# A change to a kernel

A Trainium2 kernel in raw Bass. Each change is traced through the code before it is run; then its result is given, and at the end why.

## The inputs

From the reference program:

~~~python
kernel_name = 'mk_decoder_postln_d1_seqx_r4_f02ba1'
~~~

The reference program's inputs, by name, type and shape:

~~~text
x: float32 [16, 256, 256]
ctx_1024: float32 [16, 256, 256]
itok_BxSx2_0_63: int32 [16, 256, 2]
L0_attn_qkv_weight: float32 [768, 256]
L0_attn_proj_weight: float32 [256, 256]
L0_attn_proj_bias: float32 [256]
L0_xattn_Wq: float32 [256, 256]
L0_xattn_Wk: float32 [256, 256]
L0_xattn_Wv: float32 [256, 256]
L0_xattn_Wo: float32 [256, 256]
L0_xattn_bo: float32 [256]
L0_ffn_U1: float32 [256, 64]
L0_ffn_V1: float32 [64, 1024]
L0_ffn_b1: float32 [1024]
L0_ffn_U2: float32 [1024, 64]
L0_ffn_V2: float32 [64, 256]
L0_ffn_b2: float32 [256]
~~~

## The kernel

This version passes the check below. Parts that the changes do not touch are left out, as marked.

~~~python
from contextlib import ExitStack
import numpy as np
import concourse.bass as bass
from concourse import mybir
F32 = mybir.dt.float32
F32R = mybir.dt.float32r
F16 = mybir.dt.float16
I32 = mybir.dt.int32
U32 = mybir.dt.uint32
ALU = mybir.AluOpType
ACT = mybir.ActivationFunctionType
AX = mybir.AxisListType
P = 128
B, T, C = 16, 256, 256
TT = T // P
CC = C // P
# ... lines 17 to 20 left out
TR = P // 2
SR = PR + D2
NB = 3
HEADS = [8 * c + 2 * e + 4 * s + f for c in range(CC) for e in range(2) for s in range(2) for f in range(2)]
NQ = 8
HC = 4
HP = 32
VW = P + G1
R, F = 64, 1024
FB = 512
NFB = B * T // FB
NF = F // P
SCALE = float(D2) ** -0.5
# ... lines 34 to 44 left out
def wait(eng, sem, value):
    if not isinstance(value, int) or value > 0:
        eng.wait_ge(sem, value)
def build(nc, a):
    ctx = ExitStack()
    with ctx:
# ... lines 51 to 64 left out
        w_o2 = parts("w_o2", [P, CC, C])
# ... lines 66 to 80 left out
        probs = sb("probs", [P, 4, HC, T])
# ... lines 82 to 111 left out
        x1b = sb("x1b", [P, NB, TT, C])
# ... lines 113 to 120 left out
        k_blk = [sb(f"k_blk{i}", [P, HC, 2, T], F16) for i in range(NB)]
# ... lines 122 to 128 left out
        att_fm = parts("att_fm", [P, CC, T])
        att_raw = sb("att_raw", [P, CC, T])
        y2 = sb("y2", [P, TT, C])
# ... lines 132 to 142 left out
        y3 = x_fm
        st3 = sb("st3", [P, 2, TT, 6])
        mv3 = sb("mv3", [P, 2, TT, 2])
# ... lines 146 to 149 left out
        SC = [pb(f"SC{i}", [P, HC, T]) for i in range(2)]
        FR = [pb(f"FR{i}", [P, 512]) for i in range(2)]
        BK = [pb(f"BK{i}", [P, 512]) for i in range(2)]
# ... lines 153 to 163 left out
        s_k_placed = [[sem(f"s_k_placed{i}_{e}") for e in range(2)] for i in range(NB)]
        s_k_const = sem("s_k_const")
        s_q_placed = [sem(f"s_q_placed{i}") for i in range(NB)]
# ... lines 167 to 182 left out
        s_s1_mm, s_shift_mm, s_s2_mm, s_pv_mm = map(sem, ("s_s1_mm", "s_shift_mm", "s_s2_mm", "s_pv_mm"))
# ... lines 184 to 188 left out
        s_max, s_shift_ev, s_exp = map(sem, ("s_max", "s_shift_ev", "s_exp"))
        s_pvc_ev, s_pvd_ev = sem("s_pvc_ev"), sem("s_pvd_ev")
        s_att_ev, s_attt_ev, s_wo_ev, s_x2t_ev, s_p_ev = map(
            sem, ("s_att_ev", "s_attt_ev", "s_wo_ev", "s_x2t_ev", "s_p_ev"))
        s_gelu, s_qf_ev, s_y3 = map(sem, ("s_gelu", "s_qf_ev", "s_y3"))
# ... lines 194 to 201 left out
        s_st3, s_mv3, s_ve3 = sem("s_st3"), sem("s_mv3"), sem("s_ve3")
# ... lines 203 to 206 left out
        def wait_apart(eng, sem, value):
            wait(eng, sem, value)
            eng.sem_inc(s_apart, 1)
# ... lines 210 to 213 left out
        LAST = B - 1
# ... lines 215 to 226 left out
        SA, SB = SC
# ... lines 228 to 231 left out
        def _(sp):
            def load_x_fm(m):
                wait(sp, s_xs, m - 1)
                sp.dma_start(x_fm[:, m % 2], a["x_fm"][m]).then_inc(s_x_fm[m % 2], 16)
            def load_x_tm(m):
                wait(sp, s_proj_ev, m - 1)
                sp.dma_start(x_tm[:, m % 2], a["x_tm"][m]).then_inc(s_x_tm[m % 2], 16)
            def load_c(m):
                wait(sp, s_cs, m - 1)
                sp.dma_start(c_fm[:, m % 2], a["c_fm"][m]).then_inc(s_c_fm[m % 2], 16)
            def place_k(n):
                sp.wait_ge(s_k_rope, n + 1)
                wait(sp, s_s2_mm, NQ * (n - 2))
                for e in range(2):
                    for s in range(2):
                        for f in range(2):
                            src, dst = PR * (e + 2 * s) + D2 * f, TR * s + D2 * f
                            sp.dma_start(
                                k_blk[n % NB][dst:dst + D2].rearrange("p (c e) f t -> p c e f t", e=2)[:, :, e, f],
                                k_rope[src:src + D2]).then_inc(s_k_placed[n % NB][e], 16)
            def place_q(n):
                sp.wait_ge(s_q_rope, n + 1)
                grp = q_grp[n % NB][:].rearrange("p (c e) t -> p e c t", e=2)
                for s in range(2):
                    src, dst = TR * s + PR, TR * s
                    sp.dma_start(grp[dst:dst + PR, 1], grp[src:src + PR, 0]).then_inc(s_q_placed[n % NB], 16)
            def stage_in(k, dst, name):
                sp.dma_start(dst, a[name]).then_inc(s_stage[k], 16)
            for c in range(2):
                sp.dma_start(pos[64 * c:64 * c + 64], a["pos"][c].unsqueeze(0).broadcast_to([4, B, T])
                             ).then_inc(s_pos, 16)
            load_x_fm(0)
            for c in range(CC):
                sp.dma_start(split[KV1 + c][0], a["w_kv1"][:, 2 * C * c:2 * C * (c + 1)]).then_inc(s_stage[KV1 + c], 16)
            stage_in(Q1, split[Q1][0], "w_q1")
            stage_in(P1, split[P1][0], "w_p1")
            sp.dma_start(vk_mask[:], a["vk_mask"]).then_inc(s_early_const, 16)
            load_x_fm(1)
            sp.dma_start(ident[:], a["ident"]).then_inc(s_early_const, 16)
# ... lines 271 to 274 left out
            sp.wait_ge(s_k_zeros, NB)
            for i in range(NB):
                for s in range(2):
                    sp.dma_start(k_blk[i][TR * s + PR:TR * (s + 1)].rearrange("p g f t -> p (g f t)"),
                                 a["shift_rows"]).then_inc(s_k_const, 16)
            sp.wait_ge(s_tab, 1)
            for half_, what in ((0, 0), (1, 0)):
                for c in range(2):
                    sp.dma_start(a["rope"][0, c, half_].rearrange("f (b t) -> (f b) t", b=B),
                                 tab[64 * c:64 * c + 64, what]).then_inc(s_tab_out, 16)
            sp.wait_ge(s_tab, 3)
            for half_, what in ((0, 2), (1, 1)):
                for c in range(2):
                    sp.dma_start(a["rope"][1, c, half_].rearrange("f (b t) -> (f b) t", b=B),
                                 tab[64 * c:64 * c + 64, what]).then_inc(s_tab_out, 16)
            sp.wait_ge(s_tab_out, 16 * 8)
            def tables_in(lo, hi, done):
                for i, dst in enumerate((cos_t, sin_t)):
                    sp.dma_start(dst[:, lo:hi], a["rope"][i].rearrange("c h f n -> (c h f) n")[:, lo:hi].unsqueeze(0)
# ... lines 294 to 297 left out
            def keep(q):
                sp.wait_ge(s_x2b, q + 1)
                sp.dma_start(a["x2"][q], x2b[:, q % 2]).then_inc(s_x2_out[q % 2], 16)
            sp.dma_start(b_o2[:], a["b_o2"].unsqueeze(0).broadcast_to([P, C])).then_inc(s_b_o2, 16)
            load_x_fm(2)
            stage_in(O2, split[O2][0], "w_o2")
# ... lines 304 to 311 left out
            for k in range(2):
                sp.dma_start(w_u1[:, :, R * k:R * k + R], a["w_u1"]).then_inc(s_w_rest, 16)
            for dst, name in ((w_u2, "w_u2"), (b_ff1, "b_ff1")):
                sp.dma_start(dst[:], a[name]).then_inc(s_w_rest, 16)
            place_k(1)
            sp.dma_start(b_ff2[:], a["b_ff2"].unsqueeze(0).broadcast_to([P, C])).then_inc(s_b_ff2, 16)
# ... lines 318 to 320 left out
            for b in range(B):
# ... lines 322 to 331 left out
                if b % 2 == 0 and on(b + 4):
                    tables_of_pair(b // 2 + 1)
                if on(b + 4):
                    load_x_tm(b + 4)
            def fetch(i, h):
                sp.dma_start(x2_blk[:, h], a["x2"][bass.ds(2 * i + h, 1)].rearrange("o p t c -> (o p) t c")
                             ).then_inc(s_x2_in[h], 16)
# ... lines 339 to 345 stand in the diff
                    sp.dma_start(a["out"][bass.ds(2 * i + h, 1)].rearrange("o p t c -> (o p) t c"),
                                 y_out[:, h]).then_inc(s_out[h], 16)
            sp.wait_ge(s_proj_ev, B)
            for h in range(2):
                sp.wait_ge(s_x2_out[h], 16)
                fetch(0, h)
            keep(LAST - 1)
            keep(LAST)
            for h in range(2):
                sp.wait_ge(s_x2_out[h], 16 * (B // 2))
            with sp.Fori(0, NFB - 1) as i:
                ffn_block(i)
            ffn_block(NFB - 1, more=False)
            for h in range(2):
                sp.wait_ge(s_out[h], 16 * NFB)
        @block.gpsimd
        def _(pool):
            def split_in(m, src, dst, loaded, used, s_hi, s_lo):
                pool.wait_ge(loaded[m % 2], 16 * (m // 2 + 1))
                for done, count in used:
                    wait(pool, done, count)
                hi, lo, x = flat(dst[0][:]), flat(dst[1][:]), flat(src[:, m % 2])
                pool.tensor_scalar(hi, x, 1.0, 0.0, ALU.mult, ALU.add).then_inc(s_hi, 1)
# ... lines 369 to 374 left out
            def residual_bias(m):
# ... lines 376 to 378 left out
                pool.tensor_tensor(x_tm[:, m % 2], x_tm[:, m % 2], b_p1[:].unsqueeze(1).broadcast_to([P, TT, C]),
                                   ALU.add).then_inc(s_xb, 1)
            def rope_k(n):
# ... lines 382 to 390 left out
                if n >= 1:
                    for e in range(2):
                        pool.wait_ge(s_k_placed[(n - 1) % NB][e], 16 * N_K_DMA * ((n - 1) // NB + 1))
                pool.wait_ge(s_k_part, 2 * n + 2)
                pool.tensor_tensor(k_rope[:], k_cos[:], k_sin[:], ALU.add).then_inc(s_k_rope, 1)
            def rope_q(n):
# ... lines 397 to 401 left out
                wait(pool, s_s2_mm, NQ * (n - 2))
                pool.wait_ge(s_q_part, 2 * n + 2)
                pool.tensor_tensor(q_grp[n % NB][:].rearrange("p (c e) t -> p e c t", e=2)[:, 0], q_cos[:], q_sin[:],
                                   ALU.add).then_inc(s_q_rope, 1)
            def att_scale(p):
                pool.wait_ge(s_rden2, p + 1)
                out = flat(lin_tm[:]).rearrange("p (q b u d) -> p q b u d", q=2, b=T // HP, u=2)
                for half in range(2):
                    part = slice(2 * half, 2 * half + 2)
                    pool.tensor_tensor(out[:, :, :, half], o_tok[:, part, :, 0:D2],
                                       rden2[:, part].unsqueeze(3).broadcast_to([P, 2, T // HP, D2]), ALU.mult
                                       ).then_inc(s_att_ev, 1)
            def att_lo(p):
                pool.wait_ge(s_att_hi, p + 1)
                pool.wait_ge(s_att_raw, p + 1)
                pool.tensor_tensor(flat(att_fm[1][:]), flat(att_raw[:]), flat(att_fm[0][:]).bitcast(F32), ALU.subtract
                                   ).then_inc(s_attt_ev, 1)
# ... lines 419 to 425 left out
            def residual2(n):
# ... lines 427 to 429 left out
                wait(pool, s_wo_ev, n - 2)
                pool.tensor_tensor(x1b[:, n % NB], x1_tm[:], b_o2[:].unsqueeze(1).broadcast_to([P, TT, C]),
                                   ALU.add).then_inc(s_x1b, 1)
            def norm2(q):
                pool.wait_ge(s_ve2, 2 * q + 2)
                pool.tensor_tensor(rs2[:], ve2[:], minus_half[:], ALU.pow).then_inc(s_rs2, 1)
                pool.wait_ge(s_rs2, q + 1)
                wait(pool, s_x2t_mm, q)
                for t in range(TT):
                    pool.tensor_scalar(x2_tm[:, t], y2[:, t], nm2[:, t:t + 1], rs2[:, t:t + 1],
                                       ALU.add, ALU.mult).then_inc(s_x2, 1)
            def keep_x2(q):
                pool.wait_ge(s_x2, 2 * q + 2)
                if q == 0:
                    pool.wait_ge(s_b_ff2, 16)
                wait(pool, s_x2_out[q % 2], 16 * (q // 2))
                pool.tensor_tensor(x2b[:, q % 2], x2_tm[:],
                                   b_ff2[:].unsqueeze(1).broadcast_to([P, TT, C]), ALU.add).then_inc(s_x2b, 1)
            def step(b):
                n, m, p, q = b + 2, b + 3, b - 1, b - 2
                if on(q):
                    norm2(q)
# ... lines 452 to 455 left out
                if on(p):
                    att_scale(p)
                if on(n):
                    rope_k(n)
                if on(p):
                    att_lo(p)
                if on(m):
                    residual_bias(m)
                if on(q):
                    keep_x2(q)
# ... lines 466 to 473 left out
            for i in range(NB):
                pool.memset(k_blk[i][:].bitcast(F32), 0.0).then_inc(s_k_zeros, 1)
            for i in range(NB):
# ... lines 477 to 493 left out
            rope_k(1)
            split_c(2)
            rstd1(1)
            weights_lo(O2, s_qo_lo)
            split_x(3)
            residual2(1)
# ... lines 500 to 511 stand in the diff
                for h in range(2):
                    pool.wait_ge(s_ve3, 4 * i + 2 * h + 2)
                    pool.tensor_tensor(rs3[:, h], ve3[:, h], minus_half[:], ALU.pow).then_inc(s_rs3, 1)
                    wait_apart(pool, s_rs3, 2 * i + h + 1)
                    if not isinstance(i, int) or i > 0:
                        wait_apart(pool, s_out[h], 16 * i)
                    for t in range(TT):
                        pool.tensor_scalar(y_out[:, h, t], y3[:, h, t], nm3[:, h, t:t + 1], rs3[:, h, t:t + 1],
                                           ALU.add, ALU.mult).then_inc(s_y, 1)
            norm3(0)
            with pool.Fori(1, NFB) as i:
                norm3(i)
        @block.scalar
        def _(act):
# ... lines 526 to 540 left out
            act.activation(tab[:, 2], red[:, 0], ACT.Sin, scale=-1.0).then_inc(s_tab, 1)
            act.wait_ge(s_ones, 1)
            def ev_q1(m):
                act.wait_ge(s_q1_mm, m + 1)
                act.activation(q1_fm[:].rearrange("p c t -> p (c t)"), BK[0][:], ACT.Relu).then_inc(s_q1_ev, 1)
# ... lines 546 to 549 left out
            def ev_v2(n, src=BK[0]):
                if n == 0:
                    act.wait_ge(s_v_ones, NB)
                act.wait_ge(s_v2_mm, n + 1)
                act.activation(v_aug[n % NB][:, :, :, 0:D2],
                               src[:].rearrange("p (t h d) -> p t h d", t=TT, h=H2),
                               ACT.Copy).then_inc(s_v2_ev, 1)
            def ev_k2(n, src=FR[0]):
                act.wait_ge(s_k2_mm, n + 1)
                wait(act, s_k_rope, n)
                act.activation(flat(k16[:]), src[:], ACT.Copy).then_inc(s_k2_ev, 1)
            def ev_q2(n, src=FR[0]):
                act.wait_ge(s_q2_mm, n + 1)
                wait(act, s_q_rope, n)
                act.activation(flat(q16[:]), src[:], ACT.Copy).then_inc(s_q2_ev, 1)
            def ev_shift(b):
                act.wait_ge(s_shift_mm, b + 1)
                act.activation(q_grp[b % NB][TR + PR:P], shift_t16[TR + PR:P].unsqueeze(1).broadcast_to([PR, HC, T]),
                               ACT.Copy).then_inc(s_shift_ev, 1)
# ... lines 569 to 571 left out
            def norm1(n):
                act.wait_ge(s_mr1, n + 1)
                wait(act, s_x1b, n)
                for t in range(TT):
                    act.activation(x1_tm[:, t], y1[:, t], ACT.Identity, bias=mr1[:, t:t + 1],
                                   scale=rs1[:, t:t + 1]).then_inc(s_x1, 1)
            def ev_att(p):
                act.wait_ge(s_att_raw, p + 1)
                wait(act, s_wo_mm, p)
                act.activation(flat(att_fm[0][:]), flat(att_raw[:]), ACT.Copy).then_inc(s_att_hi, 1)
# ... lines 582 to 584 left out
            def ev_x2t(q):
                act.wait_ge(s_x2t_mm, q + 1)
                act.activation(x2_fm[:].rearrange("p c t -> p (c t)"), FR[1][:], ACT.Copy).then_inc(s_x2t_ev, 1)
            def ev_p(q):
                act.wait_ge(s_p_mm, q + 1)
                wait(act, s_p_ev, q)
                act.activation(p_hi[R:P], FR[1][R:P, 0:T], ACT.Copy).then_inc(s_p_hi, 1)
                act.activation(p_fm[0:R, q * T:(q + 1) * T], FR[1][0:R, 0:T], ACT.Copy).then_inc(s_p_hi, 1)
            def exp_chunk(b, j):
                if b == 0 and j == 0:
                    act.wait_ge(s_tab_out, 16 * 8)
                    act.wait_ge(s_w_lo, N_DVE_LO)
                    act.wait_ge(s_qo_lo, 2)
                    act.wait_ge(s_ff_lo, 2)
                act.wait_ge(s_s2_mm, NQ * b + j + 1)
                wait(act, s_pv_mm, NQ * b + j - 3)
                act.activation(probs[:, j % 4], SB[:], ACT.Exp, scale=SCALE).then_inc(s_exp, 1)
            def step(b):
                n, m, p, q = b + 2, b + 3, b - 1, b - 2
                if on(p):
                    exp_chunk(p, 7)
                if on(b):
                    ev_shift(b)
                if on(m):
                    ev_kv1(m, 0, FR[1])
                    ev_q1(m)
                if on(b):
                    exp_chunk(b, 0)
                if on(m):
                    ev_kv1(m, 1, FR[0])
                if on(b):
                    exp_chunk(b, 1)
# ... lines 617 to 620 left out
                if on(b):
                    exp_chunk(b, 2)
                if on(n):
                    ev_x1(n)
                if on(b):
                    exp_chunk(b, 3)
                if on(p):
                    ev_att(p)
                if on(q):
                    ev_x2t(q)
                if on(n):
                    ev_q2(n)
                if on(q):
                    ev_p(q)
                if on(b):
                    exp_chunk(b, 4)
                if on(b):
                    exp_chunk(b, 5)
# ... lines 639 to 642 left out
                if on(b):
                    exp_chunk(b, 6)
# ... lines 645 to 662 left out
            act.preload_act_table(ACT.Exp)
            ev_kv1(2, 0, BK[1])
            ev_kv1(2, 1, FR[1])
            weights_hi(V1)
            ev_q1(2)
            norm1(1)
            weights_hi(DD2)
# ... lines 670 to 678 stand in the diff
                act.wait_ge(s_h_mm, NF * i + f + 1)
                act.activation(gel[:, f % 4], SC[f % 4 // 2][:].rearrange("p h t -> p (h t)")[
                    :, FB * (f % 2):FB * (f % 2) + FB], ACT.Gelu_apprx_tanh,
                    bias=b_ff1[:, f:f + 1]).then_inc(s_gelu, 1)
# ... lines 683 to 701 stand in the diff
            ev_qf(NFB - 1)
        @block.vector
        def _(dve):
            dve.memset(shift16[:].bitcast(F32), 0.0).then_inc(s_zeros, 1)
            for i in range(NB):
                dve.memset(q_grp[i][:].bitcast(F32), 0.0).then_inc(s_q_zeros, 1)
            dve.wait_ge(s_pos, 16 * 3)
# ... lines 709 to 712 left out
            for k, quarter in enumerate((0.0, 0.25)):
                ins = dve.tensor_scalar(turns[:, k], ang[:], 1.0 / TWO_PI, quarter, ALU.mult, ALU.add)
            ins.then_inc(s_ang, 1)
            dve.wait_ge(s_ang, 3)
            dve.tensor_scalar(turns[:], turns[:], MAGIC, -MAGIC, ALU.add, ALU.add).then_inc(s_ang, 1)
            dve.wait_ge(s_ang, 4)
            dve.scalar_tensor_tensor(red[:], turns[:], -PI_A, ang[:].unsqueeze(1).broadcast_to([P, 2, T]),
                                     ALU.mult, ALU.add).then_inc(s_ang, 1)
            dve.wait_ge(s_ang, 5)
            dve.scalar_tensor_tensor(red[:], turns[:], -PI_B, red[:], ALU.mult, ALU.add).then_inc(s_ang, 1)
# ... lines 723 to 728 left out
            dve.scalar_tensor_tensor(red[:], turns[:], -PI_C, red[:], ALU.mult, ALU.add).then_inc(s_ang, 1)
# ... lines 730 to 732 left out
            dve.tensor_scalar(red[:, 1], red[:, 1], HALF_PI, None, ALU.add).then_inc(s_red, 1)
# ... lines 734 to 743 left out
            def lin(n, src=FR):
                den = [src[t][:, 0:CC * VW].rearrange("p (c e) -> p c e", c=CC) for t in range(TT)]
                for t in range(TT):
                    dve.wait_ge(s_lin_mm, 2 * n + t + 1)
                    dve.tensor_scalar(den1[:, t], den[t][:, :, P:VW], DEN_EPS, None, ALU.add).then_inc(s_lin_den, 1)
# ... lines 749 to 764 left out
            def rope_k_first():
# ... lines 766 to 771 left out
                dve.tensor_tensor(k_rope[:], k_cos[:], k_sin[:], ALU.add).then_inc(s_k_rope, 1)
# ... lines 773 to 775 left out
            def rope_q(n):
                q_halves(n)
                if n == 0:
                    dve.wait_ge(s_q_zeros, NB)
# ... lines 780 to 783 left out
            def rope_q_sum(n):
                wait(dve, s_s2_mm, NQ * (n - 2))
                dve.wait_ge(s_q_part, 2 * n + 2)
                dve.tensor_tensor(q_grp[n % NB][:].rearrange("p (c e) t -> p e c t", e=2)[:, 0], q_cos[:], q_sin[:],
                                  ALU.add).then_inc(s_q_rope, 1)
# ... lines 789 to 792 left out
            def add1(n, src=FR[1]):
                dve.wait_ge(s_proj_mm, n + 1)
                dve.wait_ge(s_xb, n + 1)
                wait(dve, s_x1, 2 * n)
                dve.tensor_tensor(y1[:], src[:].rearrange("p (t c) -> p t c", t=TT), x_tm[:, n % 2], ALU.add
                                  ).then_inc(s_proj_ev, 1)
            def stats(y, ready, st, s_st, mv, s_mv, base):
                dve.wait_ge(*ready)
                for t in range(TT):
                    dve.bn_stats(st[:, t], y[:, t]).then_inc(s_st, 1)
                for t in range(TT):
                    wait_apart(dve, s_st, base + t + 1)
                    dve.bn_aggr(mv[:, t], st[:, t]).then_inc(s_mv, 1)
                dve.wait_ge(s_mv, base + TT)
            def stats1(n):
                stats(y1, (s_proj_ev, n + 1), st1, s_st1, mv1, s_mv1, 2 * n)
                dve.tensor_scalar(ve1[:], mv1[:, :, 1], LN_EPS, None, ALU.add).then_inc(s_ve1, 1)
# ... lines 810 to 814 left out
            def ev_p(p):
                dve.wait_ge(s_p_hi, 2 * p + 2)
                dve.tensor_tensor(p_fm[R:P, p * T:(p + 1) * T], FR[1][R:P, 0:T], p_hi[R:P].bitcast(F32),
                                  ALU.subtract).then_inc(s_p_ev, 1)
            def row_max(b, c, src=SA):
                t, q = c % TT, S1_GROUPS[c // TT]
                dve.wait_ge(s_s1_mm, NQ * b + c + 1)
                dve.tensor_reduce(nmax[:, t, :, 2 * q:2 * q + 2], src[:].rearrange("p (s f) t -> p s f t", s=2),
                                  AX.X, ALU.max, negate=True).then_inc(s_max, 1)
            def shift(b):
                dve.wait_ge(s_max, NQ * b + NQ)
# ... lines 826 to 828 left out
                out = shift16[:].rearrange("p t (u z h) -> p (t u) z h", u=2, z=NQ)
                dve.tensor_scalar(out[:, :, 6], src, 1.0 / MAX_UNIT, None, ALU.mult).then_inc(s_shift_part, 1)
                dve.wait_ge(s_shift_part, 2 * b + 2)
                dve.scalar_tensor_tensor(out[:, :, 7], out[:, :, 6], -MAX_UNIT, src,
                                         ALU.mult, ALU.add).then_inc(s_shift, 1)
            def ev_shift(b):
                dve.wait_ge(s_shift_mm, b + 1)
                dve.tensor_copy(q_grp[b % NB][PR:2 * PR], shift_t16[PR:2 * PR].unsqueeze(1).broadcast_to([PR, HC, T])
                                ).then_inc(s_shift_ev, 1)
            def turn_pv(b, half):
                dve.wait_ge(s_pv_mm, NQ * b + NQ // 2 * (half + 1))
                dve.transpose(o_tok[:, 2 * half:2 * half + 2].rearrange("p q b r -> p (q b r)"), BK[half][:]
                              ).then_inc((s_pvc_ev, s_pvd_ev)[half], 1)
            def att_norm(p):
                dve.wait_ge(s_pvc_ev, p + 1)
                dve.wait_ge(s_pvd_ev, p + 1)
                dve.reciprocal(rden2[:], o_tok[:, :, :, D2]).then_inc(s_rden2, 1)
            def att_turn(p):
# ... lines 847 to 857 stand in the diff
                dve.tensor_scalar(ve2[:], mv2[:, :, 1], LN_EPS, None, ALU.add).then_inc(s_ve2, 1)
                dve.tensor_scalar(nm2[:], mv2[:, :, 0], -1.0, None, ALU.mult).then_inc(s_ve2, 1)
            def step(b):
                n1, n, m, p, q = b + 1, b + 2, b + 3, b - 1, b - 2
                if on(n):
                    add1(n)
                if on(b):
                    ev_shift(b)
                if on(n1):
                    row_max(n1, 0)
                if on(q):
                    stats2(q)
# ... lines 870 to 873 left out
                if on(p):
                    turn_pv(p, 1)
                if on(n1):
                    row_max(n1, 2)
                if on(p):
                    att_norm(p)
# ... lines 880 to 883 left out
                if on(p):
                    att_turn(p)
# ... lines 886 to 893 left out
                if on(q):
                    ev_p(q)
                if on(p):
                    add2(p)
                if on(n1):
                    row_max(n1, 5)
                if on(b):
                    turn_pv(b, 0)
# ... lines 902 to 910 left out
            vk(0, BK[1])
# ... lines 912 to 918 left out
            vk(1, BK[1])
# ... lines 920 to 927 left out
            row_max(0, 1, SB)
            stats1(1)
            row_max(0, 2)
            vk(2, BK[1])
            row_max(0, 3, SB)
            lin(2, (BK[1], BK[0]))
            ev_x1(1, FR[1])
            row_max(0, 4)
            rope_q(1)
            rope_q_sum(1)
            row_max(0, 5, SB)
            lint(2, FR[1])
# ... lines 940 to 957 stand in the diff
                                  ).then_inc(s_qf_ev, 1)
                for h in range(2):
                    dve.wait_ge(s_ff_mm, 2 * i + h + 1)
                    dve.wait_ge(s_x2_in[h], 16 * (i + 1))
                    if not isinstance(i, int) or i > 0:
                        dve.wait_ge(s_y, 4 * i - 2 + 2 * h)
# ... lines 964 to 973 stand in the diff
        def _(pe):
            def product(out, lhs, rhs, chunks=range(CC)):
                for c in chunks:
                    for k, (i, j) in enumerate(((0, 0), (0, 1), (1, 0))):
                        mm = pe.matmul(out, lhs(i, c), rhs(j, c), start=(c + k == 0), stop=(c + k == CC + 1))
                return mm
            def feature_major(out, w, col, x):
                for o in range(CC):
                    mm = product(out[:, o * T:(o + 1) * T],
                                 lambda i, c: w[i][:, c, col + o * P:col + (o + 1) * P], lambda i, c: x[i][:, c])
                return mm
            def q1(m):
                if m >= 3:
                    pe.wait_ge(s_v2_ev, m - 1)
                feature_major(BK[0], w_q1, 0, xs_fm).then_inc(s_q1_mm, 1)
# ... lines 989 to 995 left out
            def kv1_first():
                pe.wait_ge(s_xs, 1)
                for c in range(CC):
                    pe.wait_ge(s_w_lo, KV1 + c + 1)
                    for t in range(TT):
                        mm = product((FR[1], FR[0])[t][:], lambda i, c: xs_fm[i][:, c, t * P:(t + 1) * P],
                                     lambda i, c: w_kv1[i][:, c], chunks=(c,))
                        if c == CC - 1:
                            mm.then_inc(s_kv1_mm, 1)
            def project(dst, src, w, t):
                return product(dst[:, t * C:(t + 1) * C], lambda i, c: src[i][:, c, t * P:(t + 1) * P],
                               lambda i, c: w[i][:, c])
# ... lines 1008 to 1012 left out
            def v2(n, out=BK[0]):
                if n >= 2:
                    pe.wait_ge(s_pvc_ev, n - 1)
                for t in range(TT):
                    mm = project(out, cs_fm, w_v2, t)
                mm.then_inc(s_v2_mm, 1)
            def vk(m, out=FR[1]):
                pe.wait_ge(s_kv1_ev, 2 * m + 2)
                for c in range(CC):
                    for t in range(TT):
                        mm = pe.matmul(out[:, c * VW:(c + 1) * VW], kv1_tm[:, t, c, 0:P], kv1_tm[:, t, CC + c],
                                       start=(t == 0), stop=(t == TT - 1))
                mm.then_inc(s_vk_mm, 1)
            def lin(m, t, out):
# ... lines 1027 to 1031 left out
                elif m >= 5:
                    pe.wait_ge(s_p_ev, m - 4)
                for c in range(CC):
                    mm = pe.matmul(out[:, c * VW:(c + 1) * VW], q1_fm[:, c, t * P:(t + 1) * P], vk_sb[:, c],
                                   start=True, stop=True)
                mm.then_inc(s_lin_mm, 1)
            def turn(dst, src, done):
                for c in range(CC):
                    for t in range(TT):
                        mm = pe.transpose(dst[:, c * T + t * P:c * T + (t + 1) * P], src[:, t, c * P:(c + 1) * P],
                                          ident[:])
                mm.then_inc(done, 1)
# ... lines 1044 to 1046 left out
            def proj1(m, out=FR[1]):
                pe.wait_ge(s_lint_ev, m + 1)
                for t in range(TT):
                    mm = project(out, lin_fm, w_p1, t)
                mm.then_inc(s_proj_mm, 1)
# ... lines 1052 to 1059 left out
            def scores1(n, c):
                t, q = c % TT, S1_GROUPS[c // TT]
                out = SC[c % 2] if n == 0 else SA
                if n == 0 and c == 0:
                    pe.wait_ge(s_k_const, 16 * 2 * NB)
                if c == 0:
                    pe.wait_ge(s_k_placed[n % NB][0], 16 * N_K_DMA * (n // NB + 1))
                    pe.wait_ge(s_q_rope, n + 1)
                if c == HC:
                    pe.wait_ge(s_k_placed[n % NB][1], 16 * N_K_DMA * (n // NB + 1))
                    pe.wait_ge(s_q_placed[n % NB], 16 * N_Q_DMA * (n // NB + 1))
                wait(pe, s_max, NQ * n + c if n > 0 else c - 1)
                for s in range(2):
                    rows = slice(TR * s, TR * s + SR)
                    mm = pe.matmul(out[:, 2 * s:2 * s + 2].rearrange("p h t -> p (h t)"),
                                   q_grp[n % NB][rows, q, t * P:(t + 1) * P],
                                   k_blk[n % NB][rows, q].rearrange("p f t -> p (f t)"), start=True, stop=True)
                mm.then_inc(s_s1_mm, 1)
            def shift_t(b):
                if b == 0:
                    pe.wait_ge(s_w_rest, 16 * N_W_REST)
                    pe.wait_ge(s_q2_ev, 2)
                pe.wait_ge(s_shift, b + 1)
                if on(b + 2):
                    pe.wait_ge(s_lint_ev, b + 3)
                else:
                    pe.wait_ge(s_q2_ev, B)
                for t in range(TT):
                    mm = pe.transpose(shift_t16[:, t * P:(t + 1) * P], shift16[:, t], ident16[:])
# ... lines 1089 to 1101 stand in the diff
                q, t = j // 2, j % 2
                pe.wait_ge(s_exp, NQ * b + j + 1)
                if j == 0:
# ... lines 1105 to 1123 stand in the diff
                if on(q + 5):
                    pe.wait_ge(s_vk_ev, q + 6)
                elif q + 5 == B:
                    pe.wait_ge(s_proj_ev, B)
                else:
                    pe.wait_ge(s_p_ev, q)
                turn(FR[1], x2_tm, s_x2t_mm)
            def p_ff(q):
                pe.wait_ge(s_x2t_ev, q + 1)
                for c in range(CC):
                    mm = pe.matmul(FR[1][:, 0:T], w_u1[:, c], x2_fm[:, c], start=(c == 0), stop=(c == CC - 1))
                mm.then_inc(s_p_mm, 1)
            def step(b):
# ... lines 1137 to 1139 left out
                if on(p):
                    scores2(p, 7)
                if on(b):
                    shift_t(b)
# ... lines 1144 to 1148 left out
                if on(b):
                    scores2(b, 0)
                if on(p):
                    pv(p, 6)
                    pv(p, 7)
# ... lines 1154 to 1157 left out
                if on(b):
                    scores2(b, 1)
# ... lines 1160 to 1163 left out
                if on(b):
                    scores2(b, 2)
                    pv(b, 0)
                    pv(b, 1)
# ... lines 1168 to 1173 left out
                if on(b):
                    scores2(b, 3)
                if on(q):
                    x2_t(q)
                if on(n):
                    q2(n)
                if on(q):
                    p_ff(q)
                if on(p):
                    wo(p)
                if on(n1):
                    scores1(n1, 5)
                if on(b):
                    scores2(b, 4)
                    pv(b, 2)
                    pv(b, 3)
# ... lines 1190 to 1194 left out
                if on(b):
                    scores2(b, 5)
# ... lines 1197 to 1202 left out
                if on(b):
                    scores2(b, 6)
                    pv(b, 4)
                    pv(b, 5)
# ... lines 1207 to 1209 left out
            for _ in range(6):
                pe.matmul(BK[1][:], kv1_tm[:, 0, 0, 0:P], kv1_tm[:].rearrange("p t c e -> p (t c e)")[:, 0:512],
# ... lines 1212 to 1217 left out
            vk(0, out=BK[1])
# ... lines 1219 to 1231 left out
            vk(1, out=BK[1])
# ... lines 1233 to 1240 left out
            kv1(2, 0, BK[1])
# ... lines 1242 to 1251 left out
            vk(2, out=BK[1])
            scores1(0, 3)
            x1_t(1, FR[1])
            lin(2, 0, BK[1])
            lin(2, 1, BK[0])
            scores1(0, 4)
            q2(1)
            scores1(0, 5)
            lin_t(2, FR[1])
# ... lines 1261 to 1271 stand in the diff
                wait_apart(pe, s_gelu, NF * i + f + 1)
                out = SC[f % 4 // 2][:].rearrange("p h t -> p (h t)")[:, FB * (f % 2):FB * (f % 2) + FB]
                for k in range(2):
                    mm = pe.matmul(out, w_v1[k][:, f * P:(f + 1) * P], p_fm[:, bass.ds(i * FB, FB)],
                                   start=(k == 0), stop=(k == 1))
                mm.then_inc(s_h_mm, 1)
# ... lines 1278 to 1291 stand in the diff
                            mm = pe.matmul(BK[h][:, t * C:(t + 1) * C], qf_fm[a_][:, tok], w_d2[b_][:],
                                           start=(k == 0), stop=(k == 2))
                    mm.then_inc(s_ff_mm, 1)
            def ffn_block(i):
                pe.wait_ge(s_p_ev, 2 * i + 2)
                for f in range(0, NF, 2):
                    h_ff(i, f)
                    h_ff(i, f + 1)
                    if f == 4:
                        v2_ff(i - 1)
                    if f >= 2:
# ... lines 1303 to 1326 stand in the diff
    import concourse.bacc as bacc
    from concourse.bass_utils import run_bass_kernel_spmd
    def chunks(w):
        return np.ascontiguousarray(w.reshape(-1, P, w.shape[1]).transpose(1, 0, 2))
    get = {k: np.asarray(v) for k, v in inputs.items()}
    x, c = get["x"], get["ctx_1024"]
    rows, heads = np.arange(P), np.arange(G1)
    vk_mask = np.concatenate([rows[:, None] // D1 == rows[None] // D1, rows[:, None] // D1 == heads[None]], 1)
    shift_rows = np.zeros((PR, NQ, T), np.float16)
    for i in range(NQ):
        shift_rows[D2 + i, i] = MAX_UNIT
        shift_rows[D2 + NQ + i, i] = 1.0
# ... lines 1339 to 1342 left out
    arrays = {
        "x_fm": x.reshape(B, T, CC, P).transpose(0, 3, 2, 1),
        "c_fm": c.reshape(B, T, CC, P).transpose(0, 3, 2, 1),
        "x_tm": x.reshape(B, TT, P, C).transpose(0, 2, 1, 3),
# ... lines 1347 to 1353 left out
        "w_o2": chunks(get["L0_xattn_Wo"].T[by_turned]).reshape(P, -1),
# ... lines 1355 to 1358 left out
        "b_ff1": get["L0_ffn_b1"].reshape(NF, P).T,
# ... lines 1360 to 1366 left out
        "freq": np.tile(np.repeat(inv_freq, B), 2).reshape(P, 1).astype(np.float32),
# ... lines 1368 to 1372 left out
    aps["rope"] = nc.dram_tensor("rope_tables", (2, 2, 2, 4, B * T), F16, kind="Internal").ap()
    aps["x2"] = nc.dram_tensor("x2_kept", (B, P, TT, C), F32, kind="Internal").ap()
    aps["out"] = nc.dram_tensor("out_0", (B, P, TT, C), F32, kind="ExternalOutput").ap()
# ... lines 1376 to 1378 left out
    return np.ascontiguousarray(out.transpose(0, 2, 1, 3)).reshape(B, T, C)
~~~

## The check

Each version is built for the chip and then run in the instruction-level simulator with its race detector on. The run must end, and the outputs must be finite and agree with the reference within bounds. A version can fail by a data race, a semaphore race, a deadlock, NaN or inf, wrong values, a read of memory that it has not written, or a refusal by the build. The simulator fills memory that was never written with NaN and refuses most reads of bytes that still belong to an earlier tile. The race detector takes semaphore waits and drains, with what follows from them, as order. Queue order serves between TensorE's matmuls and transposes, except in the row-tile case below; on another engine it does not order a compute instruction's write after an earlier compute instruction's read, whatever the distance. It also counts as data races, when nothing orders them, two engines on one PSUM bank and 32-partition quadrant, reads included; two matmuls from different row tiles of one tiling mode into one bank and quadrant; and two Pool instructions in which different Q7 cores both read or both write the same 16 partitions, the cores being counted from each operand's start partition. A wait on an engine's compute instruction covers its earlier compute instructions. Most reads of SBUF or PSUM bytes last written under another tensor's name are refused, padding included.

## Change 1, to the kernel above

~~~diff
--- before.py
+++ after.py
@@ -339,7 +339,7 @@
             def ffn_block(i, more=True):
                 for h in range(2):
                     if more:
-                        sp.wait_ge(s_y3, 2 * i + h + 3)
+                        sp.wait_ge(s_y3, 2 * i + h + 1)
                         fetch(i + 1, h)
                 for h in range(2):
                     sp.wait_ge(s_y, 4 * i + 2 * h + 2)
@@ -500,12 +500,16 @@
             weights_lo(V1, s_ff_lo)
             weights_lo(DD2, s_ff_lo)
             residual_bias(2)
-            for b in range(B):
+            for b in range(LAST):
                 step(b)
+            norm2(LAST - 2)
+            att_scale(LAST - 1)
+            att_lo(LAST - 1)
+            keep_x2(LAST - 2)
             att_scale(LAST)
             norm2(LAST - 1)
+            att_lo(LAST)
             keep_x2(LAST - 1)
-            att_lo(LAST)
             norm2(LAST)
             keep_x2(LAST)
             def norm3(i):
@@ -670,9 +674,24 @@
             ev_x1(1, FR[1])
             ev_q2(1)
             ev_lint(2, FR[1])
-            for b in range(B):
+            def last_step():
+                exp_chunk(LAST - 1, 7)
+                ev_shift(LAST)
+                exp_chunk(LAST, 0)
+                exp_chunk(LAST, 1)
+                ev_x2t(LAST - 2)
+                exp_chunk(LAST, 2)
+                exp_chunk(LAST, 3)
+                ev_p(LAST - 2)
+                exp_chunk(LAST, 4)
+                ev_att(LAST - 1)
+                exp_chunk(LAST, 5)
+                exp_chunk(LAST, 6)
+                exp_chunk(LAST, 7)
+            for b in range(LAST):
                 step(b)
-            exp_chunk(LAST, 7)
+            last_step()
+            act.preload_act_table(ACT.Gelu_apprx_tanh)
             act.sem_inc(s_gelu, 4)
             def gelu(i, f):
                 wait(act, s_u2_mm, NF * i + f + 1)
@@ -683,19 +702,27 @@
             def ev_qf(i):
                 act.wait_ge(s_u2_mm, NF * i + NF + 4)
                 act.activation(qf_fm[0][:], FR[0][:], ACT.Copy).then_inc(s_qf_hi, 1)
-            act.wait_ge(s_pv_mm, NQ * B)
+            act.wait_ge(s_pv_mm, NQ * B - 2)
             gelu(0, 0)
             gelu(0, 1)
+            act.wait_ge(s_pv_mm, NQ * B)
+            gelu(0, 2)
+            gelu(0, 3)
+            gelu(0, 4)
             ev_att(LAST)
-            for f in range(2, 6):
-                gelu(0, f)
+            gelu(0, 5)
             ev_x2t(LAST - 1)
             gelu(0, 6)
+            gelu(0, 7)
             ev_p(LAST - 1)
-            gelu(0, 7)
+            ev_qf(0)
+            for f in range(5):
+                gelu(1, f)
             ev_x2t(LAST)
+            for f in range(5, NF):
+                gelu(1, f)
             ev_p(LAST)
-            with act.Fori(1, NFB) as i:
+            with act.Fori(2, NFB) as i:
                 ev_qf(i - 1)
                 for f in range(NF):
                     gelu(i, f)
@@ -847,11 +874,11 @@
                 dve.wait_ge(s_att_ev, 2 * p + 2)
                 wait(dve, s_attt_ev, p)
                 dve.transpose(flat(att_raw[:]), flat(lin_tm[:])).then_inc(s_att_raw, 1)
-            def add2(p):
+            def add2(p, src=BK[1]):
                 dve.wait_ge(s_wo_mm, p + 1)
                 dve.wait_ge(s_x1b, p + 1)
                 wait(dve, s_x2, 2 * p)
-                dve.tensor_tensor(y2[:], BK[1][:].rearrange("p (t c) -> p t c", t=TT), x1b[:, p % NB], ALU.add
+                dve.tensor_tensor(y2[:], src[:].rearrange("p (t c) -> p t c", t=TT), x1b[:, p % NB], ALU.add
                                   ).then_inc(s_wo_ev, 1)
             def stats2(p):
                 stats(y2, (s_wo_ev, p + 1), st2, s_st2, mv2, s_mv2, 2 * p)
@@ -940,18 +967,23 @@
             row_max(0, 6)
             row_max(0, 7, SB)
             shift(0)
-            for b in range(B):
+            for b in range(LAST):
                 step(b)
-            dve.sem_inc(s_qf_ev, 1)
-            dve.sem_inc(s_y3, 2)
+            ev_shift(LAST)
+            stats2(LAST - 2)
+            turn_pv(LAST - 1, 1)
+            att_norm(LAST - 1)
+            att_turn(LAST - 1)
+            ev_p(LAST - 2)
+            turn_pv(LAST, 0)
+            add2(LAST - 1, FR[0])
             turn_pv(LAST, 1)
             att_norm(LAST)
+            stats2(LAST - 1)
             att_turn(LAST)
-            stats2(LAST - 1)
+            ev_p(LAST - 1)
             add2(LAST)
-            ev_p(LAST - 1)
             stats2(LAST)
-            ev_p(LAST)
             def ffn_block(i):
                 dve.wait_ge(s_qf_hi, i + 1)
                 dve.tensor_tensor(qf_fm[1][:], FR[0][:], qf_fm[0][:].bitcast(F32), ALU.subtract
@@ -964,10 +996,11 @@
                     dve.tensor_tensor(y3[:, h], BK[h][:].rearrange("p (t c) -> p t c", t=TT), x2_blk[:, h], ALU.add
                                       ).then_inc(s_y3, 1)
                 for h in range(2):
-                    stats(y3[:, h], (s_y3, 2 * i + h + 3), st3[:, h], s_st3, mv3[:, h], s_mv3, 4 * i + 2 * h)
+                    stats(y3[:, h], (s_y3, 2 * i + h + 1), st3[:, h], s_st3, mv3[:, h], s_mv3, 4 * i + 2 * h)
                     dve.tensor_scalar(ve3[:, h], mv3[:, h, :, 1], LN_EPS, None, ALU.add).then_inc(s_ve3, 1)
                     dve.tensor_scalar(nm3[:, h], mv3[:, h, :, 0], -1.0, None, ALU.mult).then_inc(s_ve3, 1)
             ffn_block(0)
+            ev_p(LAST)
             with dve.Fori(1, NFB) as i:
                 ffn_block(i)
         @block.tensor
@@ -1089,13 +1122,17 @@
                 mm.then_inc(s_shift_mm, 1)
             def scores2(b, j):
                 q, t = j // 2, j % 2
+                out = SC[j % 2] if b == LAST else SB
                 if j == 0:
                     pe.wait_ge(s_shift_ev, 2 * b + 2)
-                wait(pe, s_exp, NQ * b + j)
+                if b < LAST:
+                    wait(pe, s_exp, NQ * b + j)
+                elif j > 0:
+                    pe.wait_ge(s_exp, NQ * b + j - 1)
                 for f in range(2):
                     for s in range(2):
                         rows = slice(TR * s, TR * (s + 1))
-                        mm = pe.matmul(SB[:, 2 * s + f], k_blk[b % NB][rows, q, f, t * P:(t + 1) * P],
+                        mm = pe.matmul(out[:, 2 * s + f], k_blk[b % NB][rows, q, f, t * P:(t + 1) * P],
                                        q_grp[b % NB][rows, q], start=True, stop=True)
                 mm.then_inc(s_s2_mm, 1)
             def pv(b, j):
@@ -1105,19 +1142,23 @@
                     pe.wait_ge(s_v2_ev, min(b + 2, B))
                     if on(b + 3):
                         pe.wait_ge(s_q1_ev, b + 4)
-                if j == 4:
+                    if b == LAST:
+                        pe.wait_ge(s_pvc_ev, b)
+                if j == 4 and b < LAST:
                     wait(pe, s_wo_ev, b)
+                elif j == 4:
+                    pe.wait_ge(s_pvd_ev, b)
                 for k in range(HC):
                     mm = pe.matmul(BK[q // 2][HP * k:HP * (k + 1), (q % 2) * T:(q % 2 + 1) * T],
                                    v_aug[b % NB][:, t, HC * q + k], probs[:, j % 4, k],
                                    start=(t == 0), stop=(t == TT - 1))
                 mm.then_inc(s_pv_mm, 1)
-            def wo(p):
+            def wo(p, out=BK[1]):
                 if p == 0:
                     pe.wait_ge(s_qo_lo, 2)
                 pe.wait_ge(s_attt_ev, p + 1)
                 for t in range(TT):
-                    mm = project(BK[1], att_fm, w_o2, t)
+                    mm = project(out, att_fm, w_o2, t)
                 mm.then_inc(s_wo_mm, 1)
             def x2_t(q):
                 pe.wait_ge(s_x2, 2 * q + 2)
@@ -1261,11 +1302,31 @@
             scores1(0, 6)
             scores1(0, 7)
             proj1(2)
-            for b in range(B):
+            def last_step():
+                scores2(LAST - 1, 7)
+                shift_t(LAST)
+                scores2(LAST, 0)
+                scores2(LAST, 1)
+                pv(LAST - 1, 6)
+                pv(LAST - 1, 7)
+                scores2(LAST, 2)
+                x2_t(LAST - 2)
+                scores2(LAST, 3)
+                pv(LAST, 0)
+                pv(LAST, 1)
+                p_ff(LAST - 2)
+                scores2(LAST, 4)
+                scores2(LAST, 5)
+                pv(LAST, 2)
+                pv(LAST, 3)
+                scores2(LAST, 6)
+                scores2(LAST, 7)
+                pv(LAST, 4)
+                pv(LAST, 5)
+                wo(LAST - 1, FR[0])
+            for b in range(LAST):
                 step(b)
-            scores2(LAST, 7)
-            pv(LAST, 6)
-            pv(LAST, 7)
+            last_step()
             pe.sem_inc(s_u2_mm, 4)
             pe.wait_ge(s_ff_lo, 2)
             def h_ff(i, f):
@@ -1278,14 +1339,19 @@
             def u2_ff(i, f):
                 for k in range(2):
                     pe.wait_ge(s_gelu, NF * i + f + k + 5)
-                    if f + k == 0:
-                        pe.wait_ge(s_qf_ev, i + 1)
+                    if f + k == 0 and isinstance(i, int) and i == 0:
+                        pe.wait_ge(s_wo_ev, LAST)
+                    elif f + k == 0:
+                        pe.wait_ge(s_qf_ev, i)
                     pe.matmul(FR[0][R * k:R * k + R, :], w_u2[:, f + k], gel[:, (f + k) % 4],
                               start=(f == 0), stop=(f == NF - 2)).then_inc(s_u2_mm, 1)
             def v2_ff(i):
-                pe.wait_ge(s_qf_ev, i + 2)
+                pe.wait_ge(s_qf_ev, i + 1)
                 for h in range(2):
-                    pe.wait_ge(s_y3, 2 * i + h + 1)
+                    if not isinstance(i, int) or i > 0:
+                        pe.wait_ge(s_y3, 2 * i + h - 1)
+                    else:
+                        pe.wait_ge((s_pvc_ev, s_wo_ev)[h], B)
                     for t in range(TT):
                         tok = slice((2 * h + t) * P, (2 * h + t + 1) * P)
                         for k, (a_, b_) in enumerate(((0, 0), (0, 1), (1, 0))):
@@ -1303,24 +1369,41 @@
                         u2_ff(i, f - 2)
                 u2_ff(i, NF - 2)
             pe.wait_ge(s_p_ev, 2)
+            pe.wait_ge(s_exp, NQ * B - 1)
             h_ff(0, 0)
             h_ff(0, 1)
+            pv(LAST, 6)
+            pv(LAST, 7)
             h_ff(0, 2)
             h_ff(0, 3)
             u2_ff(0, 0)
             h_ff(0, 4)
             h_ff(0, 5)
-            wo(LAST)
             u2_ff(0, 2)
             x2_t(LAST - 1)
-            p_ff(LAST - 1)
             h_ff(0, 6)
             h_ff(0, 7)
             u2_ff(0, 4)
+            p_ff(LAST - 1)
+            wo(LAST)
             u2_ff(0, 6)
+            pe.wait_ge(s_p_ev, 4)
+            h_ff(1, 0)
+            h_ff(1, 1)
+            h_ff(1, 2)
+            h_ff(1, 3)
+            u2_ff(1, 0)
+            h_ff(1, 4)
+            h_ff(1, 5)
+            v2_ff(0)
+            u2_ff(1, 2)
             x2_t(LAST)
+            h_ff(1, 6)
+            h_ff(1, 7)
+            u2_ff(1, 4)
             p_ff(LAST)
-            with pe.Fori(1, NFB) as i:
+            u2_ff(1, 6)
+            with pe.Fori(2, NFB) as i:
                 ffn_block(i)
             v2_ff(NFB - 1)
 def kernel(**inputs):
~~~

### Trace

1. Hunks, in order.
- SP `ffn_block`: the `s_y3` threshold drops by 2.
- Pool: the loop runs to `LAST`; step 15 is written out by hand; `att_lo(LAST)` now precedes `keep_x2(LAST - 1)`.
- ACT: `last_step` written out, `exp_chunk(LAST, 7)` moved inside it, Gelu table preload added. `exp_chunk` itself is untouched.
- ACT tail: first wait becomes `NQ * B - 2`; FFN blocks 0 and 1 unrolled; `Fori(2, NFB)`.
- DVE `add2` gets `src`.
- DVE tail: `sem_inc(s_qf_ev, 1)` and `sem_inc(s_y3, 2)` removed; `add2(LAST - 1, FR[0])`; `ev_p(LAST)` after `ffn_block(0)`; `stats` threshold drops by 2.
- PE `scores2`: for `b == LAST` the output is `SC[j % 2]` and the `s_exp` wait is one lower, none for j = 0.
- PE `pv`: new waits on `s_pvc_ev`, `s_pvd_ev` for `LAST`; `wo` gets `out`.
- PE `last_step`; `wo(LAST - 1, FR[0])`.
- PE `u2_ff`, `v2_ff`: thresholds on `s_qf_ev`, `s_y3`, plus first-block waits.
- PE tail: `pv(LAST, 6)`, `pv(LAST, 7)` after `h_ff(0, 1)`; block 1 unrolled; `Fori(2, NFB)`.

2. Constants: LAST = 15, NQ = 8, NF = 8, NFB = 8. `SA, SB = SC`, so SA = SC[0], SB = SC[1], each [128, 4, 256] fp32 = 4 KiB per partition, two banks.

3. Who reads the score banks for batch 15? The writer is `out = SC[j % 2] if b == LAST else SB`: j = 0, 2, 4, 6 go to SA, j = 1, 3, 5, 7 to SB. The reader is the printed line `act.activation(probs[:, j % 4], SB[:], ACT.Exp, scale=SCALE)`, with no `src` argument and outside the diff. Every `exp_chunk(15, j)` reads SB. The printed `exp_chunk` is complete, and no call in `last_step` names SA.

4. First trips of batch 15 on PE: `scores2(14, 7)` writes SB, `s_s2_mm` reaches 120. `shift_t(15)` waits `s_shift` ≥ 16. `scores2(15, 0)` waits `s_shift_ev` ≥ 32, writes SA, `s_s2_mm` = 121. Is SA free? Its last reader in the printed loop is `row_max(15, c)`; `shift(15)` waits `s_max` ≥ 128 and `shift_t(15)` waits on `s_shift`, so that write is ordered after the reductions.

5. `scores2(15, 1)` waits `s_exp >= NQ * b + j - 1` = 120 and writes SB. `s_exp` counts one per chunk: `exp_chunk(14, 7)` brings it to 120, `exp_chunk(15, 0)` to 121. So the write is ordered after the read by `exp_chunk(14, 7)` only.

6. `exp_chunk(15, 0)` waits `s_s2_mm` ≥ 121 and `s_pv_mm` ≥ 117, then reads SB. 121 is met by `scores2(15, 0)`; `scores2(15, 1)` would be 122. `s_pv_mm` ≥ 117 is `pv(14, 4)`, issued in step 14. The read is therefore not after the write of `scores2(15, 1)`.

7. Is the write after the read by another route? PE's waits before `scores2(15, 1)`: `s_shift_ev` ≥ 32 covers ACT up to `ev_shift(15)`, which precedes `exp_chunk(15, 0)` in `last_step`; `s_exp` ≥ 120 is earlier still; `s_q2_ev` ≥ 16 in `shift_t` (the `on(17)` branch being off) comes from an earlier step. None names an ACT instruction at or after `exp_chunk(15, 0)`. The four matmuls of `scores2(15, 1)` write both banks of SB on all 128 partitions while ScalarE may read all of SB. The Trainium skill, "PSUM — Partial Sum Buffer", states that a TensorE write and a ScalarE read on one bank and quadrant collide and must be kept apart by semaphore. The pair is unordered on every schedule.

8. Middle and last trips show the same shape. `scores2(15, 3)` waits `s_exp` ≥ 122 (`exp_chunk(15, 1)`) and writes SB; `exp_chunk(15, 2)` waits `s_s2_mm` ≥ 123 and reads SB: unordered. `scores2(15, 7)` follows `pv(15, 3)` (`s_exp` ≥ 124) and waits 126, while `exp_chunk(15, 6)` is increment 127: unordered again. Besides the race, even chunks take their exponent from the wrong chunk's scores, so batch 15 would be numerically wrong; that shows only at the output, later.

9. Can anything fail before step 6? Steps 0 to 14 keep `wait(pe, s_exp, NQ * b + j)`, SB, and the `s_wo_ev` wait at j = 4, since `b < LAST`. To reach the race: ACT runs `exp_chunk(14, 7)` (needs 120), `ev_shift(15)` (needs `s_shift_mm` ≥ 16); DVE starts its tail with `ev_shift(LAST)`. `shift(15)` is presumably called in lines 902 to 910's neighbourhood of DVE `step`, which is left out. On the printed lines no cycle blocks the path to `scores2(15, 1)`.

10. New operands: `wo(14, FR[0])` writes [128, 512] fp32 in two halves of 256 columns, one bank; `add2` reads one PSUM tensor and one SBUF tensor. `sem_inc`, `Fori(2, NFB)` and `preload_act_table` take the forms already printed. The `isinstance` branches in `u2_ff` and `v2_ff` are evaluated at trace time. No allocation grows.

11. Counters after removing the offsets. `s_y3`: `y3[:, h]` of block i brings it to 2i + h + 1, which matches SP's and `stats`' new thresholds. `v2_ff(i)` waits 2i + h − 1, the read of BK[h] in block i − 1: for i = 1, 1 and 2. In the loop `v2_ff(i - 1)` starts at 1, so the value stays positive. `s_qf_ev`: block i gives i + 1; `v2_ff(i)` waits i + 1, `u2_ff(i, 0)` waits i, the read of FR[0] in block i − 1. `u2_ff(0, 0)` waits `s_wo_ev` ≥ 15, which is `add2(14, FR[0])`. `v2_ff(0)` waits `s_pvc_ev` ≥ 16 for BK[0] and `s_wo_ev` ≥ 16 for BK[1]. These agree.

12. BK reuse at the end: `pv(15, 0)` waits `s_pvc_ev` ≥ 15, `pv(15, 4)` waits `s_pvd_ev` ≥ 15, the two `turn_pv(14, ·)` reads. `wo(15)` waits `s_attt_ev` ≥ 16, which follows `turn_pv(15, 1)` through `att_norm`, `att_scale`, `att_turn`, `att_lo`.

13. FFN start: `h_ff(0, 0)` and `h_ff(0, 1)` write SC[0] after `s_exp` ≥ 127; `h_ff(0, 2)` writes SC[1] after `pv(15, 7)` has waited `s_exp` ≥ 128. `wo(14)` needs `ev_att(14)` and `att_lo(14)`, both reachable: `att_turn(14)` follows `turn_pv(14, 1)`, which needs `pv(14, 7)` = 120. `ev_att(15)` after `gelu(0, 4)` needs only `pv(15, 7)` and `wo(14)`, both issued earlier on PE. No cycle turned up here; all of it lies after step 7 in any case.

14. Weighing: the first fault met is the unordered pair on SB between `scores2(15, 1)` and `exp_chunk(15, 0)`, certain on every schedule because no wait links them; it repeats at j = 2/3, 4/5, 6/7. Wrong values for batch 15, possibly inf from an unmatched read, rank below it, as they follow the race. The forecast is a data race on the PSUM banks of SB.

Verdict before the run: it fails with a data race (chance of passing: 2 in 100).

### Result

The version failed with a data race.

~~~text
PsumBankConflict: PSUM bank conflict (core 0): Activation READ(SC1) and the earlier PE WRITE(SC1) both use PSUM bank 2, partitions 0-31, and nothing orders them: the earlier instruction is PE instruction #2907 and engine Activation is only synchronized with PE instructions through #2904.
Prior Instruction I-7719 :  PE Matmult out=[dt.float32@SC1_set+256:[[1024, 128], [1, 256]]] in=[dt.float16@q_grp0_set:[[1024, 64], [1, 256]], dt.float16@k_blk0_set+384:[[2048, 64], [1, 128]]] start_tensor_calc=True stop_tensor_calc=True tile_size=(64, 128) tile_position=(0, 0) 
Current Instruction I-2254 : ACT Activation wait:S[s_pv_mm]>=117 out=[dt.float32@probs_set:[[4096, 128], [1, 1024]]] in=[dt.float32@SC1_set:[[1024, 128], [1, 1024]], 0, 0.25, 0] func=ActivationFunctionType.Exp  update:S[s_exp]++1
~~~

## Trying a fix

Trace steps 3 to 7 found it: the read waiting `s_pv_mm` >= 117 is `exp_chunk(15, 0)` on `SB` (SC1), and PE #2907 writing SC1+256 belongs to `scores2(15, 1)`. The reader must follow the writer's alternation; serializing the writes would leave even chunks reading wrong scores.

~~~diff
--- before.py
+++ after.py
@@ -603,5 +603,6 @@
                 act.wait_ge(s_s2_mm, NQ * b + j + 1)
                 wait(act, s_pv_mm, NQ * b + j - 3)
-                act.activation(probs[:, j % 4], SB[:], ACT.Exp, scale=SCALE).then_inc(s_exp, 1)
+                src = SC[j % 2] if b == LAST else SB
+                act.activation(probs[:, j % 4], src[:], ACT.Exp, scale=SCALE).then_inc(s_exp, 1)
             def step(b):
                 n, m, p, q = b + 2, b + 3, b - 1, b - 2
~~~

Each chunk of batch 15 now reads the buffer that `scores2` filled, and the wait for `NQ * b + j - 1` exponents covers the read two chunks earlier. The entry wait of 127 covers the last SA read before `h_ff(0, 0)`. No count or space changes. The remaining risk is a fault hidden in the reordered tail, perhaps through left-out allocations of `gel` or `qf_fm`; the printed waits show no cycle, so a pass is likelier. Chance of passing: 83 in 100.

The patched version passed the check.

The pass confirms that `exp_chunk` and `scores2` now agree on `SC[j % 2]` for the last batch, and that the reordered tail holds no further fault the check can see. It settles nothing about the chip. The patch cures the fault without an added wait and keeps the alternation. The forecast's "covers the read two chunks earlier" holds for j from 1 on; at j = 1 that earlier read is `exp_chunk(14, 7)` on SB. At j = 0 there is no `s_exp` wait: the earlier reads of SA are those of `row_max(15, c)`, and their order rests on the wait for `s_shift` in `shift_t(15)`, with the call of `shift(15)` in left-out lines.

## Why change 1 failed

The deciding rule, from the message and the Trainium skill, "PSUM — Partial Sum Buffer": two engines on one bank and quadrant need a semaphore between them. Before the change, `wait(pe, s_exp, NQ * b + j)` kept each SB write behind the previous chunk's read. On a chip the skill page gives a collision error and wrong reads, and even chunks would exponentiate the wrong scores (not run).

The trace in hindsight. Steps 3 and 5 to 7 decided it; the counts 120, 121, 122 and 117 recount correctly, and the message fits that pair. Step 8's counts (122, 123, 124, 126, 127) hold; those later pairs were not reported, and the repair removes them together with the wrong-buffer fault. Step 9 guessed where `shift(15)` is called, and step 4 rested on that left-out call for SA. The patched version keeps the lines of steps 10 to 13 unchanged, and the check found no deadlock or race in them.

To carry over. When a change makes a producer alternate between PSUM buffers and lowers its wait to match, check that every reader, including functions outside the diff, selects the buffer by the same expression. Then recount which read the lowered wait actually covers.
